# A change to a kernel

A Trainium2 kernel in Tile. Each change is traced through the code before it is run; then its result is given, and at the end why.

## The inputs

From the reference program:

~~~python
kernel_name = 'mk_xattn_seq_d1_seqx_r4_088bf2'
_drawn_inputs = setup_inputs
def setup_inputs(seed: int=0):
    np.random.seed(seed)
    _w = jnp.asarray
    def _rec_inputs():
        import jax
        import jax.numpy as jnp
        _rk = jax.random.key(seed)
        x = -0.000719 + 1.001 * jax.random.normal(jax.random.fold_in(_rk, 1), (8, 112, 320), jnp.float32)
        _lenS = 112 - jax.random.randint(jax.random.fold_in(_rk, 7), (8,), 0, max(1, 112 // 4) + 1, jnp.int32)
        _lenS2 = 375 - jax.random.randint(jax.random.fold_in(_rk, 8), (8,), 0, max(1, 375 // 4) + 1, jnp.int32)
        _ctx_2048P = jax.random.normal(jax.random.fold_in(_rk, 11), (8, 16, 512), jnp.float32)
        _ctx_2048c = jax.random.dirichlet(jax.random.fold_in(_rk, 511), 0.3 * jnp.ones((16,), jnp.float32), (8, 375))
        _ctx_2048t = jnp.einsum('bsk,bkd->bsd', _ctx_2048c, _ctx_2048P)
        _ctx_2048t = _ctx_2048t * jax.lax.rsqrt(jnp.mean(jnp.square(_ctx_2048t)) + 1e-12) * 0.953939
        ctx_2048 = 0.00257118 + 0.99863 * (_ctx_2048t + 0.3 * jax.random.normal(jax.random.fold_in(_rk, 611), (8, 375, 512), jnp.float32))
        fside_S_0 = jax.random.uniform(jax.random.fold_in(_rk, 12), (112,), jnp.float32, 0.0, 0.999706)
        return (x, ctx_2048, fside_S_0)
    x, ctx_2048, fside_S_0 = _rec_inputs()
    def _L0_xattn_setup():
        import jax, jax.numpy as jnp
        import numpy as np
        HEADS = 20
        NUM_TOKENS = 4
        IP_SCALE = 1.0
        SEM_SCALE = 0.5
        RESCALE = 1.0
        EPS = 1e-12
        def _l2norm(x, axis=-1):
            n = jnp.sqrt(jnp.sum(x * x, axis=axis, keepdims=True))
            return x / jnp.maximum(n, EPS)
        key = jax.random.key(seed)
        ks = jax.random.split(key, 10)
        B, S, C = (2, 256, 320)
        T, E = (81, 512)
        inp = {'hidden_states': jax.random.normal(ks[0], (B, S, C), jnp.float32), 'encoder_hidden_states': jax.random.normal(ks[1], (B, T, E), jnp.float32), 'spatial_mask': jax.random.uniform(ks[2], (S,), jnp.float32), 'W_q': jax.random.normal(ks[3], (C, C), jnp.float32) * C ** (-0.5), 'W_k': jax.random.normal(ks[4], (E, C), jnp.float32) * E ** (-0.5), 'W_v': jax.random.normal(ks[5], (E, C), jnp.float32) * E ** (-0.5), 'W_k_ip': jax.random.normal(ks[6], (E, C), jnp.float32) * E ** (-0.5), 'W_v_ip': jax.random.normal(ks[7], (E, C), jnp.float32) * E ** (-0.5), 'W_out': jax.random.normal(ks[8], (C, C), jnp.float32) * C ** (-0.5), 'b_out': jnp.zeros((C,), jnp.float32)}
        return inp
    _L0_xattn_all = _L0_xattn_setup()
    _L0_xattn_in = {k: v for k, v in _L0_xattn_all.items() if k in ('W_q', 'W_k', 'W_v', 'W_k_ip', 'W_v_ip', 'W_out', 'b_out')}
    del _L0_xattn_all
    return {'x': x, 'ctx_2048': ctx_2048, 'fside_S_0': fside_S_0, 'L0_xattn_W_q': _L0_xattn_in['W_q'], 'L0_xattn_W_k': _L0_xattn_in['W_k'], 'L0_xattn_W_v': _L0_xattn_in['W_v'], 'L0_xattn_W_k_ip': _L0_xattn_in['W_k_ip'], 'L0_xattn_W_v_ip': _L0_xattn_in['W_v_ip'], 'L0_xattn_W_out': _L0_xattn_in['W_out'], 'L0_xattn_b_out': _L0_xattn_in['b_out']}
def setup_inputs(seed=0):
    import zlib
    import numpy as np
    out = dict(_drawn_inputs(seed))
    spreads = {'L0_xattn_b_out': (0.0, 0.1)}
    factors = {}
    for name, (base, spread) in spreads.items():
        noise = np.random.default_rng([zlib.crc32(name.encode()), seed]).standard_normal(out[name].shape)
        drawn = base * np.exp(spread * noise) if base else spread * noise
        out[name] = jnp.asarray(drawn.astype(out[name].dtype))
    for name, factor in factors.items():
        out[name] = (out[name] * factor).astype(out[name].dtype)
    return out
~~~

## The kernel

This version passes the check below.

~~~python
from contextlib import ExitStack
import concourse.bass as bass
import concourse.tile as tile
from concourse import mybir
from concourse.masks import make_identity
from concourse._compat import with_exitstack
F32 = mybir.dt.float32
AF = mybir.ActivationFunctionType
ALU = mybir.AluOpType
AX = mybir.AxisListType
HEADS = 20
NIP = 4
SEM_SCALE = 0.5
EPS = 1e-12
@with_exitstack
def kernel_body(
    ctx: ExitStack,
    tc: tile.TileContext,
    x: bass.AP,
    ehs: bass.AP,
    smask: bass.AP,
    w_q: bass.AP,
    w_k: bass.AP,
    w_v: bass.AP,
    w_k_ip: bass.AP,
    w_v_ip: bass.AP,
    w_out: bass.AP,
    b_out: bass.AP,
    out: bass.AP,
):
    nc = tc.nc
    P = 128
    B, S, C = x.shape
    T, E = ehs.shape[1:]
    H = HEADS
    D = C // H
    TT = T - NIP
    NT = (T + P - 1) // P
    TP = NT * P
    NE = E // P
    HC = P // D
    NC = (C + P - 1) // P
    CP = NC * P
    RG = 32
    HN = H * NIP
    VW = NIP + 1 + D
    UW = TT + VW
    UV = UW - D
    SCALE = D ** -0.5
    N = B * NIP
    GROUP = 4
    NG = H // GROUP
    BLK = TP // RG
    QN = P // RG
    WC = [UW - c * P for c in range(NT)]
    OFF = [QN * sum(WC[:c]) for c in range(NT)]
    UCOL = QN * sum(WC)
    GCOL = [sum(UV - k * P for k in range(c)) for c in range(NT + 1)]
    assert (H, D, NC, NT, P) == (20, 16, 3, 3, 128) and RG == 2 * D
    groups = [[i * HC + 2 * a + r for a in range(GROUP)] for i in range(2) for r in range(2)]
    groups.append([2 * HC + a for a in range(GROUP)])
    const = ctx.enter_context(tc.tile_pool(name="const", bufs=1))
    io = ctx.enter_context(tc.tile_pool(name="io", bufs=2))
    work = ctx.enter_context(tc.tile_pool(name="work", bufs=2))
    small = ctx.enter_context(tc.tile_pool(name="small", bufs=3))
    dram = ctx.enter_context(tc.tile_pool(name="dram", bufs=2, space=bass.MemoryType.DRAM))
    ps_qd = ctx.enter_context(tc.tile_pool(name="ps_qd", bufs=4, space=bass.MemoryType.PSUM))
    ps_sc = ctx.enter_context(tc.tile_pool(name="ps_sc", bufs=2, space=bass.MemoryType.PSUM))
    ps_mm = ctx.enter_context(tc.tile_pool(name="ps_mm", bufs=2, space=bass.MemoryType.PSUM))
    def bank(name, spare=False):
        if spare:
            return ps_sc.tile([P, 512], F32, tag="sc", name=name)
        return ps_mm.tile([P, 512], F32, tag="mm", name=name)
    engines = {mybir.EngineType.PE, mybir.EngineType.SP, mybir.EngineType.DVE}
    ctx.enter_context(tc.manual_schedule(engines=engines))
    prologue = ctx.enter_context(ExitStack())
    prologue.enter_context(tc.manual_schedule())
    x_sb = const.tile([S, B, C], F32, tag="x_sb", name="x_sb")
    wq_sb = const.tile([P, NC, CP], F32, tag="wq_sb", name="wq_sb")
    wk_sb = const.tile([P, NE, CP], F32, tag="wk_sb", name="wk_sb")
    wv_sb = const.tile([P, NE, C], F32, tag="wv_sb", name="wv_sb")
    wip = work.tile([P, UCOL], F32, tag="u", name="wip")
    wkip_sb = wip[:, : NE * CP].rearrange("p (e f) -> p e f", f=CP)
    wvip_sb = wip[:, NE * CP : NE * (CP + C)].rearrange("p (e f) -> p e f", f=C)
    wo_sb = const.tile([P, NC, C], F32, tag="wo_sb", name="wo_sb")
    ip_sb = const.tile([N, E], F32, tag="ip_sb", name="ip_sb")
    sm_sb = const.tile([S, 1], F32, tag="sm_sb", name="sm_sb")
    bias_sb = const.tile([S, C], F32, tag="bias_sb", name="bias_sb")
    FULL = C // P
    REST = C - FULL * P
    def load_channels(eng, t, w):
        eng.dma_start(t[:, :FULL, :C], w[: FULL * P, :].rearrange("(i p) f -> p i f", p=P))
        eng.dma_start(t[:REST, FULL, :C], w[FULL * P :, :])
    def load_embed(eng, t, w):
        eng.dma_start(t[:, :, :C], w.rearrange("(e p) f -> p e f", p=P))
    def spread(eng, t):
        v = t[:, :, FULL * P :].rearrange("p k (a r d) -> p k a r d", r=2, d=D)
        for a in (3, 2, 1):
            eng.tensor_copy(v[:, :, a, 0, :], v[:, :, a // 2, a % 2, :])
        eng.memset(v[:, :, :, 1, :], 0.0)
    def load_ctx(b):
        ct = io.tile([P, NT, E], F32, tag="ct", name=f"ct_{b}")
        for c in range(NT):
            rows = min(P, T - c * P)
            some = rows - rows % 16
            nc.sync.dma_start(ct[:some, c, :], ehs[b, c * P : c * P + some, :])
            if some < rows:
                nc.sync.dma_start(ct[some:rows, c, :], ehs[b, c * P + some : c * P + rows, :])
        return ct
    loaded = {0: load_ctx(0)}
    nc.scalar.dma_start(ip_sb, ehs[:, TT:, :])
    nc.scalar.dma_start(x_sb[:, 0, :], x[0])
    load_channels(nc.scalar, wq_sb, w_q)
    load_embed(nc.sync, wk_sb, w_k)
    wv_in = work.tile([P, BLK, P], F32, tag="xgT", name="wv_in")
    wv_in = wv_in.rearrange("p j k -> p (j k)")[:, : NE * C].rearrange("p (e f) -> p e f", f=C)
    load_embed(nc.sync, wv_in, w_v)
    ident = const.tile([P, P], F32, tag="ident", name="ident")
    make_identity(nc, ident)
    nc.gpsimd.memset(wq_sb[REST:, FULL, :], 0.0)
    half = const.tile([P, P], F32, tag="half", name="half")
    nc.gpsimd.memset(half, 1.0)
    for q in range(QN):
        nc.gpsimd.memset(half[q * RG : (q + 1) * RG, q * RG : (q + 1) * RG], 0.5)
    hmask = const.tile([P, HC], F32, tag="hmask", name="hmask")
    nc.vector.tensor_reduce(
        hmask, ident.rearrange("p (h d) -> p h d", d=D), AX.X, ALU.add
    )
    nc.vector.tensor_scalar_mul(hmask, hmask, SCALE)
    emask = const.tile([P, 2], F32, tag="emask", name="emask")
    nc.vector.tensor_reduce(
        emask, hmask.rearrange("p (g r) -> p r g", r=2), AX.X, ALU.add
    )
    ug = const.tile([P, GCOL[NT]], F32, tag="ug", name="ug")
    for c in range(NT):
        nc.gpsimd.memset(ug[:, GCOL[c + 1] - 1 : GCOL[c + 1]], 1.0)
    NX = 2
    x_ring = []
    for i in range(NX):
        xt = const.tile([P, QN, TP], F32, tag=f"xg_{i}", name=f"xg_{i}")
        nc.gpsimd.memset(xt, 0.0)
        x_ring.append(xt)
    attn_ring = []
    for i in range(2):
        attn_ring.append(const.tile([S, CP], F32, tag=f"attn_{i}", name=f"attn_{i}"))
    def more_constants():
        nc.gpsimd.memset(wo_sb[REST:, FULL, :], 0.0)
        for at in attn_ring:
            nc.gpsimd.memset(at[:, C:], 0.0)
    ipT = const.tile([P, NE, N], F32, tag="ipT", name="ipT")
    ipnT = const.tile([P, NE, N], F32, tag="ipnT", name="ipnT")
    kipb = const.tile([P, NC, B, HC, NIP], F32, tag="kipb", name="kipb")
    vipd = dram.tile([N, C], F32, tag="vipd", name="vipd", bufs=1)
    def order_values():
        wv_by = wv_sb.rearrange("p e (a g d) -> p e a g d", g=NG, d=D)
        for i in range(FULL):
            nc.vector.tensor_copy(
                wv_by[:, :, :, 2 * i : 2 * i + 2, :],
                wv_in[:, :, i * P : (i + 1) * P].rearrange("p e (a r d) -> p e a r d", r=2, d=D),
            )
        nc.vector.tensor_copy(
            wv_by[:, :, :, 2 * FULL, :],
            wv_in[:, :, FULL * P :].rearrange("p e (a d) -> p e a d", d=D),
        )
    def normalised_prompts():
        sq = work.tile([N, E], F32, tag="ipn", name="ipsq", bufs=1)
        ss = small.tile([N, 1], F32, tag="ipss", name="ipss", bufs=1)
        nc.vector.tensor_tensor_reduce(
            out=sq, in0=ip_sb, in1=ip_sb, scale=1.0, scalar=0.0, op0=ALU.mult, op1=ALU.add,
            accum_out=ss,
        )
        nc.vector.tensor_scalar_max(ss, ss, EPS * EPS)
        rn = small.tile([N, 1], F32, tag="iprn", name="iprn", bufs=1)
        nc.scalar.activation(rn, ss, AF.Sqrt)
        nc.vector.reciprocal(rn, rn)
        ipn = work.tile([N, E], F32, tag="ipn", name="ipn", bufs=1)
        nc.vector.tensor_scalar(ipn, ip_sb, rn, 0.5, op0=ALU.mult, op1=ALU.mult)
        yield
        for src, dst, n in ((ipn, ipnT, "n"), (ip_sb, ipT, "r")):
            ps = bank(f"ps_ipT{n}")
            for e in range(NE):
                nc.tensor.transpose(
                    ps[:, e * N : (e + 1) * N], src[:, e * P : (e + 1) * P], ident[:N, :N]
                )
            nc.vector.tensor_copy(
                dst, ps[:, : NE * N].rearrange("p (e n) -> p e n", n=N)
            )
        yield
    def prompt_projections():
        for i in range(NC):
            ps = bank(f"ps_kip{i}")
            for e in range(NE):
                nc.tensor.matmul(
                    ps[:, :N],
                    wkip_sb[:, e, i * P : (i + 1) * P],
                    ipT[:, e, :],
                    start=(e == 0),
                    stop=(e == NE - 1),
                )
            kip = work.tile([P, N], F32, tag="kip", name=f"kip_{i}")
            nc.scalar.copy(kip, ps[:, :N])
            nc.vector.tensor_tensor(
                kipb[:, i],
                kip.rearrange("p (b n) -> p b n", n=NIP).unsqueeze(2).to_broadcast([P, B, HC, NIP]),
                hmask.unsqueeze(1).unsqueeze(3).to_broadcast([P, B, HC, NIP]),
                ALU.mult,
            )
            yield
        ps = bank("ps_vip")
        for e in range(NE):
            nc.tensor.matmul(
                ps[:N, :C], ipT[:, e, :], wvip_sb[:, e, :], start=(e == 0), stop=(e == NE - 1)
            )
        vip = work.tile([N, C], F32, tag="vip", name="vip", bufs=1)
        nc.scalar.copy(vip, ps[:N, :C])
        yield
        nc.sync.dma_start(vipd, vip)
        yield
    queries = {}
    pairs = [[0]] + [list(range(b, min(b + 2, B))) for b in range(1, B, 2)]
    def project_queries(bs):
        n = len(bs)
        xT = work.tile([P, NC, 2 * S], F32, tag="xT", name=f"xT_{bs[0]}", bufs=1)
        qT = work.tile([P, NC, 2 * S], F32, tag="qT", name=f"qT_{bs[0]}", bufs=2)
        qm = work.tile([P, NC, 2, 2 * S], F32, tag="qm", name=f"qm_{bs[0]}", bufs=2)
        for j, b in enumerate(bs):
            queries[b] = (qT, qm, j)
        nc.gpsimd.memset(xT[REST:, FULL, :], 0.0)
        for i in range(NC):
            cn = min(P, C - i * P)
            ps = bank(f"ps_x_{bs[0]}_{i}", spare=bs[0] > 1 and i == 0)
            for j, b in enumerate(bs):
                nc.tensor.transpose(
                    ps[:cn, j * S : (j + 1) * S], x_sb[:, b, i * P : i * P + cn], ident[:S, :S]
                )
            nc.scalar.copy(xT[:cn, i, : n * S], ps[:cn, : n * S])
            yield
        for i in range(NC):
            ps = bank(f"ps_q_{bs[0]}_{i}")
            for j in range(NC):
                nc.tensor.matmul(
                    ps[:, : n * S],
                    wq_sb[:, j, i * P : (i + 1) * P],
                    xT[:, j, : n * S],
                    start=(j == 0),
                    stop=(j == NC - 1),
                )
            for r in range(2 if i < FULL else 1):
                nc.vector.tensor_scalar_mul(
                    qm[:, i, r, : n * S], ps[:, : n * S], emask[:, r : r + 1]
                )
            nc.scalar.copy(qT[:, i, : n * S], ps[:, : n * S])
            yield
    st = {}
    def load_next(b):
        if 2 <= b < B:
            loaded[b] = load_ctx(b)
    def begin(b):
        s = st[b] = dict(ct=loaded.pop(b))
        s["ctxT"] = work.tile([P, NE, TP], F32, tag="ctxT", name=f"ctxT_{b}")
        nc.gpsimd.memset(s["ctxT"][:, :, T:], 0.0)
        s["kT"] = work.tile([P, NC, TT], F32, tag="kT", name=f"kT_{b}")
        s["ud"] = dram.tile([P, GCOL[NT]], F32, tag="ud", name=f"ud_{b}")
        s["vext"] = work.tile([P, NT, GROUP, NG, D], F32, tag="vext", name=f"vext_{b}", bufs=1)
        s["vd"] = dram.tile([TP, C], F32, tag="vd", name=f"vd_{b}")
        s["u"] = work.tile([P, UCOL], F32, tag="u", name=f"u_{b}")
        s["vr"] = work.tile([P, BLK, NG, D], F32, tag="vr", name=f"vr_{b}")
        s["ipl"] = work.tile([S, H, NIP], F32, tag="ipl", name=f"ipl_{b}")
        s["ss"] = work.tile([S, H], F32, tag="ss", name=f"ss_{b}")
        s["pvs"] = work.tile([S, H, VW], F32, tag="pvs", name=f"pvs_{b}")
        s["vip"] = work.tile([S, NIP, H, D], F32, tag="vipb", name=f"vip_{b}")
    def region(b, c):
        w = WC[c]
        return st[b]["u"][:, OFF[c] : OFF[c] + QN * w].rearrange("p (q w) -> p q w", w=w)
    def transposed_context(b):
        begin(b)
        s = st[b]
        ct, ctxT = s["ct"], s["ctxT"]
        for c in range(NT):
            rows = min(P, TT - c * P)
            ps = bank(f"ps_c_{b}_{c}", spare=b > 1 and c == 2)
            for e in range(NE):
                nc.tensor.transpose(
                    ps[:, e * P : e * P + rows],
                    ct[:rows, c, e * P : (e + 1) * P],
                    ident[:rows, :rows],
                )
            o = ctxT[:, :, c * P : c * P + rows]
            i = ps.rearrange("p (e t) -> p e t", t=P)[:, :, :rows]
            if c % 2 and b < 2:
                nc.vector.tensor_copy(o, i)
            else:
                nc.scalar.copy(o, i)
            yield
    def gram(b):
        ctxT = st[b]["ctxT"]
        nc.gpsimd.tensor_copy(ctxT[:, :, TT:T], ipnT[:, :, b * NIP : (b + 1) * NIP])
        for c in range(NT):
            t0 = c * P
            k = min(P, TT - t0)
            ps = bank(f"ps_g_{b}_{c}")
            for e in range(NE):
                nc.tensor.matmul(
                    ps[:, : T - t0],
                    ctxT[:, e, t0 : t0 + P],
                    ctxT[:, e, t0:T],
                    start=(e == 0),
                    stop=(e == NE - 1),
                )
            g = ug[:, GCOL[c] : GCOL[c] + T - t0]
            nc.scalar.mul(g, ps[:, : T - t0], 2.0)
            nc.gpsimd.tensor_tensor(g[:, :k], g[:, :k], half[:, :k], ALU.mult)
            yield
    def gram_to_dram(b, c0=0, c1=NT):
        cols = slice(GCOL[c0], GCOL[c1])
        nc.sync.dma_start(st[b]["ud"][:, cols], ug[:, cols])
    def gram_to_groups(b, chunks):
        s = st[b]
        for c in chunks:
            for a in range(GROUP):
                nc.sync.dma_start(
                    region(b, c)[a * RG : (a + 1) * RG, :, : UV - c * P],
                    s["ud"][:, GCOL[c] : GCOL[c + 1]].rearrange("(q i) t -> i q t", i=RG),
                )
    def keys(b):
        s = st[b]
        for i in range(NC):
            ps = bank(f"ps_k_{b}_{i}")
            for e in range(NE):
                nc.tensor.matmul(
                    ps[:, :TT],
                    wk_sb[:, e, i * P : (i + 1) * P],
                    s["ctxT"][:, e, :TT],
                    start=(e == 0),
                    stop=(e == NE - 1),
                )
            nc.scalar.copy(s["kT"][:, i, :], ps[:, :TT])
            yield
    def values(b):
        s = st[b]
        ctxT, vext = s["ctxT"], s["vext"]
        for c in range(NT):
            ps = bank(f"ps_v_{b}_{c}")
            for e in range(NE):
                nc.tensor.matmul(
                    ps[:, :C],
                    ctxT[:, e, c * P : (c + 1) * P],
                    wv_sb[:, e, :],
                    start=(e == 0),
                    stop=(e == NE - 1),
                )
            nc.scalar.copy(vext[:, c].rearrange("p a g d -> p (a g d)"), ps[:, :C])
            yield
    def values_to_dram(b, eng):
        eng.dma_start(
            st[b]["vd"].rearrange("(c p) x -> p c x", p=P),
            st[b]["vext"].rearrange("p c a g d -> p c (a g d)"),
        )
    def values_to_groups(b, eng):
        s = st[b]
        w = NG * D
        for a in range(GROUP):
            eng.dma_start(
                s["vr"][a * RG : (a + 1) * RG].rearrange("p j g d -> p j (g d)"),
                s["vd"][:, a * w : (a + 1) * w].rearrange("(j i) x -> i j x", i=RG),
            )
    def prompt_values(b):
        nc.sync.dma_start(
            st[b]["vip"].rearrange("p n h d -> p (n h d)"),
            vipd[b * NIP : (b + 1) * NIP, :].rearrange("n c -> (n c)").partition_broadcast(S),
        )
    def placed(b, g):
        s = st[b]
        for c in range(NT):
            nc.gpsimd.tensor_copy(
                region(b, c)[:, :, UV - c * P :], s["vr"][:, c * QN : (c + 1) * QN, g, :]
            )
    def prompt_logits(b):
        s = st[b]
        qT, _, j = queries[b]
        ps = bank(f"ps_ip_{b}")
        for i in range(NC):
            heads = slice(0, HC, 1) if i < FULL else slice(0, HC, 2)
            hn = min(HC, H - i * HC)
            nc.tensor.matmul(
                ps[:S, i * HC * NIP : (i * HC + hn) * NIP],
                qT[:, i, j * S : (j + 1) * S],
                kipb[:, i, b, heads, :],
                start=True,
                stop=True,
            )
        nc.scalar.copy(s["ipl"], ps[:S, :HN].rearrange("p (h n) -> p h n", n=NIP))
        yield
    def scores(b, g, a):
        s = st[b]
        _, qm, j = queries[b]
        i, r = g // 2, g % 2
        ps = ps_sc.tile([P, 512], F32, tag="sc", name=f"ps_s_{b}_{g}_{a}")
        nc.tensor.matmul(
            ps[:S, :TT],
            qm[a * RG : (a + 1) * RG, i, r, j * S : (j + 1) * S],
            s["kT"][a * RG : (a + 1) * RG, i, :],
            start=True,
            stop=True,
        )
        s["sc", g, a] = ps
    def probabilities(b, g, a):
        s = st[b]
        ps = s.pop(("sc", g, a))
        nmx = small.tile([S, 1], F32, tag="nmx", name=f"nmx_{b}_{g}_{a}", bufs=4)
        nc.vector.tensor_reduce(nmx, ps[:S, :TT], AX.X, ALU.max, negate=True)
        if a == 0:
            s["p", g] = work.tile([S, GROUP, TT], F32, tag="p", name=f"p_{b}_{g}", bufs=3)
        p = s["p", g][:, a, :]
        nc.scalar.activation(p, ps[:S, :TT], AF.Exp, bias=nmx)
        xg = x_ring[(b * NG + g) % NX]
        nc.sync.dma_start(
            xg[a * RG : a * RG + S // QN, :, :TT], p
        )
    def transposed(b, g):
        xg = x_ring[(b * NG + g) % NX]
        xT = work.tile([P, BLK, P], F32, tag="xgT", name=f"xgT_{b}_{g}")
        nc.vector.transpose(
            xT.rearrange("p j (k q) -> p q j k", q=QN),
            xg.rearrange("p q (j k) -> p q j k", k=RG),
        )
        st[b]["xT", g] = xT
    def multiplied(b, g):
        s = st[b]
        xT = s.pop(("xT", g))
        banks = []
        for a in range(GROUP):
            if b == B - 1 and (g * GROUP + a) % 6 >= 4:
                banks.append(bank(f"ps_qd_{b}_{g}_{a}"))
            else:
                banks.append(ps_qd.tile([P, 512], F32, tag="qd", name=f"ps_qd_{b}_{g}_{a}"))
        for j in range(BLK):
            c, q = j // QN, j % QN
            for a in range(GROUP):
                nc.tensor.matmul(
                    banks[a][:S, j * RG : UW],
                    xT[a * RG : (a + 1) * RG, j, :S],
                    region(b, c)[a * RG : (a + 1) * RG, q, q * RG :],
                    start=(j == 0),
                    stop=(j == BLK - 1),
                )
            yield
        s["qd", g] = banks
    def reduced(b, g):
        s = st[b]
        for a, (h, ps) in enumerate(zip(groups[g], s.pop(("qd", g)))):
            nc.scalar.copy(s["pvs"][:, h, :], ps[:S, TT:UW])
            junk = small.tile([S, TT], F32, tag="junk", name=f"junk_{b}_{h}", bufs=1)
            nc.vector.tensor_tensor_reduce(
                out=junk,
                in0=ps[:S, :TT],
                in1=s["p", g][:, a, :],
                scale=1.0,
                scalar=0.0,
                op0=ALU.mult,
                op1=ALU.add,
                accum_out=s["ss"][:, h : h + 1],
            )
        del s["p", g]
    def finish(b, heads=(0, H), eng=None, late=False):
        s = st[b]
        eng = eng or nc.gpsimd
        h0, h1 = heads
        n = h1 - h0
        part = slice(h0, h1)
        def sm(name):
            return small.tile([S, H], F32, tag=name, name=f"{name}_{b}_{h0}", bufs=2)[:, :n]
        def sm4(name):
            return small.tile([S, H, NIP], F32, tag=name, name=f"{name}_{b}_{h0}", bufs=2)[:, :n]
        def over_ip(t):
            return t.unsqueeze(2).to_broadcast([S, n, NIP])
        pvs = s["pvs"][:, part]
        if not late:
            s["xb"] = work.tile([S, C], F32, tag="xb", name=f"xb_{b}", bufs=1)
            nc.gpsimd.tensor_tensor(s["xb"], x_sb[:, b, :], bias_sb, ALU.add)
        z = sm("z")
        nc.vector.tensor_copy(z, pvs[:, :, NIP])
        z2 = sm("z2")
        nc.vector.scalar_tensor_tensor(z2, z, EPS * EPS, z, ALU.mult, ALU.mult)
        rn = sm("rn")
        nc.vector.tensor_tensor(rn, s["ss"][:, part], z2, ALU.max)
        nc.scalar.activation(rn, rn, AF.Sqrt)
        nc.vector.reciprocal(rn, rn)
        zr = sm("zr")
        nc.vector.reciprocal(zr, z)
        attn = attn_ring[b % 2]
        ah = attn[:, :C].rearrange("p (h d) -> p h d", d=D)[:, part]
        eng.tensor_tensor(
            ah, pvs[:, :, NIP + 1 :], zr.unsqueeze(2).to_broadcast([S, n, D]), ALU.mult
        )
        fu = sm4("fu")
        nc.vector.tensor_tensor(fu, pvs[:, :, :NIP], over_ip(rn), ALU.mult)
        nc.vector.scalar_tensor_tensor(fu, fu, SEM_SCALE, s["ipl"][:, part], ALU.mult, ALU.add)
        mx = sm("mx")
        nc.vector.tensor_reduce(mx, fu, AX.X, ALU.max)
        nc.vector.tensor_tensor(fu, fu, over_ip(mx), ALU.subtract)
        ex = sm4("ex")
        nc.scalar.activation(ex, fu, AF.Exp)
        yield
        sx = sm("sx")
        nc.vector.tensor_reduce(sx, ex, AX.X, ALU.add)
        rx = sm("rx")
        nc.vector.reciprocal(rx, sx)
        nc.vector.tensor_scalar_mul(rx, rx, sm_sb)
        w = sm4("w")
        nc.vector.tensor_tensor(w, ex, over_ip(rx), ALU.mult)
        wv = work.tile([S, NIP, H, D], F32, tag="wv", name=f"wv_{b}_{h0}", bufs=1)[:, :, :n]
        eng.tensor_tensor(
            wv,
            s["vip"][:, :, part],
            w.rearrange("p h n -> p n h").unsqueeze(3).to_broadcast([S, NIP, n, D]),
            ALU.mult,
        )
        eng.tensor_tensor(wv[:, :2], wv[:, :2], wv[:, 2:], ALU.add)
        eng.tensor_tensor(ah, ah, wv[:, 0], ALU.add)
        eng.tensor_tensor(ah, ah, wv[:, 1], ALU.add)
        yield
        i0, i1 = h0 * D // P, -(-h1 * D // P)
        ps = bank(f"ps_a_{b}_{h0}")
        for i in range(i0, i1):
            nc.tensor.transpose(
                ps[:, i * S : (i + 1) * S], attn[:, i * P : (i + 1) * P], ident[:S, :S]
            )
        aT = work.tile([P, NC, S], F32, tag="aT", name=f"aT_{b}_{h0}")
        nc.scalar.copy(
            aT[:, i0:i1], ps[:, i0 * S : i1 * S].rearrange("p (i s) -> p i s", s=S)
        )
        yield
        if not late:
            s["o"] = bank(f"ps_o_{b}", spare=b < B - 1)
        ps = s["o"]
        for i in range(i0, i1):
            nc.tensor.matmul(
                ps[:S, :C], aT[:, i, :], wo_sb[:, i, :], start=(i == 0), stop=(i == NC - 1)
            )
        if h1 < H:
            yield
            return
        ob = work.tile([S, C], F32, tag="ob", name=f"ob_{b}", bufs=1)
        nc.vector.tensor_tensor(ob, ps[:S, :C], s["xb"], ALU.add)
        yield
        nc.sync.dma_start(out[b], ob)
        del st[b]
        yield
    def drain(*gens):
        for gen in gens:
            for _ in gen:
                pass
    LEAD = 2
    steps = [(b, g) for b in range(B) for g in range(NG)]
    gens = {}
    def run(key, make, pieces=1):
        if key not in gens:
            gens[key] = make()
        for _ in range(pieces):
            next(gens[key], None)
    def between(b, g):
        nb = b + 1
        new = nb < B
        later = [bs for bs in pairs if bs[0] == (nb if b == 0 else nb + 1)]
        if g == 0:
            if b == 0:
                run(("pp",), None)
            if new:
                run(("g", nb), lambda: gram(nb), 3)
            if b > 0:
                run(("f", b - 1), lambda: finish(b - 1))
        if g == 1:
            if new:
                run(("v", nb), lambda: values(nb), 2)
            run(("t", b), lambda: prompt_logits(b))
            if b > 0:
                run(("f", b - 1), None)
        if g == 2 and new:
            run(("v", nb), None)
            run(("k", nb), lambda: keys(nb))
        if g == 3:
            if new:
                run(("k", nb), None, 2)
            if b > 0:
                run(("f", b - 1), None)
        if g == 4:
            if nb + 1 < B:
                run(("c", nb + 1), lambda: transposed_context(nb + 1), 3)
            if b > 0:
                run(("f", b - 1), None)
        if b == 0 and g in (1, 2) or b > 0 and g == 4:
            for bs in later:
                run(("q", bs[0]), lambda: project_queries(bs), 3 if b == 0 else 6)
    prompts = normalised_prompts()
    context = transposed_context(0)
    products = gram(0)
    next(prompts)
    next(context)
    next(context)
    next(prompts)
    next(context)
    order_values()
    for c in range(NT):
        next(products)
        gram_to_dram(0, c, c + 1)
    load_embed(nc.sync, wkip_sb, w_k_ip)
    loaded[1] = load_ctx(1)
    spread(nc.gpsimd, wq_sb)
    spread(nc.gpsimd, wk_sb)
    drain(project_queries(pairs[0]))
    run(("k", 0), lambda: keys(0))
    gram_to_groups(0, range(NT))
    for a in (0, 1):
        scores(0, 0, a)
        probabilities(0, 0, a)
    run(("v", 0), lambda: values(0))
    for a in (2, 3):
        scores(0, 0, a)
        probabilities(0, 0, a)
    run(("v", 0), None, 2)
    values_to_dram(0, nc.scalar)
    for a in (0, 1):
        scores(0, 1, a)
        probabilities(0, 1, a)
    run(("k", 0), None)
    for a in (2, 3):
        scores(0, 1, a)
        probabilities(0, 1, a)
    values_to_groups(0, nc.scalar)
    transposed(0, 0)
    run(("k", 0), None)
    spread(nc.gpsimd, wkip_sb)
    load_embed(nc.sync, wvip_sb, w_v_ip)
    nc.sync.dma_start(x_sb[:, 1:5, :], x[1:5].rearrange("b s c -> s b c"))
    load_channels(nc.sync, wo_sb, w_out)
    nc.sync.dma_start(sm_sb, smask.unsqueeze(1))
    nc.sync.dma_start(bias_sb, b_out.partition_broadcast(S))
    nc.sync.dma_start(x_sb[:, 5:, :], x[5:].rearrange("b s c -> s b c"))
    drain(transposed_context(1))
    run(("pp",), prompt_projections, 3)
    placed(0, 0)
    more_constants()
    prologue.close()
    for n, (b, g) in enumerate(steps):
        coming = steps[n + LEAD] if n + LEAD < len(steps) else None
        for j, _ in enumerate(multiplied(b, g)):
            at = {0: (0, 1), 4: (2, 3)}.get(j, ())
            for a in at if coming else ():
                scores(*coming, a)
                probabilities(*coming, a)
            if j == 2 and n + 1 < len(steps):
                transposed(*steps[n + 1])
        reduced(b, g)
        if n + 1 < len(steps):
            placed(*steps[n + 1])
        new = b + 1 < B
        if g == 0 and b > 1:
            run(("f", b - 2), None)
        if new:
            if g == 1:
                gram_to_dram(b + 1)
                load_next(b + 2)
            elif g == 2:
                gram_to_groups(b + 1, (0, 1))
            elif g == 3:
                gram_to_groups(b + 1, (2,))
                values_to_dram(b + 1, nc.sync)
        if g == 1 and b == 0:
            run(("pp",), None)
        if g == 2:
            prompt_values(b)
        between(b, g)
        if g == 3 and new:
            values_to_groups(b + 1, nc.sync)
        if g == 3 and not new:
            first = finish(b, (0, FULL * HC))
            next(first)
            next(first)
    run(("f", B - 2), None)
    drain(first)
    drain(finish(B - 1, (FULL * HC, H), nc.vector, late=True))
_INS = [
    "x",
    "ctx_2048",
    "fside_S_0",
    "L0_xattn_W_q",
    "L0_xattn_W_k",
    "L0_xattn_W_v",
    "L0_xattn_W_k_ip",
    "L0_xattn_W_v_ip",
    "L0_xattn_W_out",
    "L0_xattn_b_out",
]
_OUTS = [((8, 112, 320), "float32")]
def kernel(**inputs):
    import numpy as _np
    import concourse.bacc as _bacc
    import concourse.tile as _tile
    from concourse import mybir as _mybir
    from concourse.bass_utils import run_bass_kernel_spmd as _run
    nc = _bacc.Bacc("TRN2", target_bir_lowering=False, num_devices=1)
    arrays, args = {}, []
    for name in _INS:
        a = _np.ascontiguousarray(inputs[name])
        arrays[f"in_{name}_dram"] = a
        args.append(
            nc.dram_tensor(
                f"in_{name}_dram", a.shape, _mybir.dt.from_np(a.dtype), kind="ExternalInput"
            ).ap()
        )
    for i, (shape, dtype) in enumerate(_OUTS):
        dt = _mybir.dt.from_np(_np.dtype(dtype))
        args.append(nc.dram_tensor(f"out_{i}_dram", shape, dt, kind="ExternalOutput").ap())
    with _tile.TileContext(nc) as tc:
        kernel_body(tc, *args)
    r = _run(nc, [arrays], core_ids=[0])
    got = tuple(r.results[0][f"out_{i}_dram"] for i in range(len(_OUTS)))
    return got[0]
~~~

## The check

Each version is built for the chip and then run in the instruction-level simulator with its race detector on. The run must end, and the outputs must be finite and agree with the reference within bounds. A version can fail by a data race, a semaphore race, a deadlock, NaN or inf, wrong values, a read of memory that it has not written, or a refusal by the build. The simulator fills memory that was never written with NaN and refuses most reads of bytes that still belong to an earlier tile. Tile gives a tile its slot at its first write; tiles of one tag take their slots in the order in which the code first writes them, while other ready work may be reordered; a deadlock over slots is found when the kernel is built.

## Change 1, to the kernel above

~~~diff
--- before.py
+++ after.py
@@ -420,10 +420,15 @@
     def transposed(b, g):
         xg = x_ring[(b * NG + g) % NX]
         xT = work.tile([P, BLK, P], F32, tag="xgT", name=f"xgT_{b}_{g}")
-        nc.vector.transpose(
-            xT.rearrange("p j (k q) -> p q j k", q=QN),
-            xg.rearrange("p q (j k) -> p q j k", k=RG),
-        )
+        rows = xT.rearrange("p j (k q) -> p q j k", q=QN)
+        blocks = xg.rearrange("p q (j k) -> p q j k", k=RG)
+        if b == B - 1 and g > 0:
+            xq = work.tile([P, NE, TP], F32, tag="ctxT", name=f"xq_{b}_{g}")
+            xq = xq.rearrange("p e t -> p (e t)").rearrange("p (q j k) -> p q j k", q=QN, k=RG)
+            nc.vector.transpose(xq, blocks)
+            nc.scalar.copy(rows, xq)
+        else:
+            nc.vector.transpose(rows, blocks)
         st[b]["xT", g] = xT
     def multiplied(b, g):
         s = st[b]
@@ -462,7 +467,7 @@
                 accum_out=s["ss"][:, h : h + 1],
             )
         del s["p", g]
-    def finish(b, heads=(0, H), eng=None, late=False):
+    def finish(b, heads=(0, H), eng=None):
         s = st[b]
         eng = eng or nc.gpsimd
         h0, h1 = heads
@@ -474,25 +479,24 @@
             return small.tile([S, H, NIP], F32, tag=name, name=f"{name}_{b}_{h0}", bufs=2)[:, :n]
         def over_ip(t):
             return t.unsqueeze(2).to_broadcast([S, n, NIP])
+        def over_d(t):
+            return t.unsqueeze(2).to_broadcast([S, n, D])
         pvs = s["pvs"][:, part]
-        if not late:
+        z = pvs[:, :, NIP]
+        if h0 == 0:
             s["xb"] = work.tile([S, C], F32, tag="xb", name=f"xb_{b}", bufs=1)
             nc.gpsimd.tensor_tensor(s["xb"], x_sb[:, b, :], bias_sb, ALU.add)
-        z = sm("z")
-        nc.vector.tensor_copy(z, pvs[:, :, NIP])
         z2 = sm("z2")
         nc.vector.scalar_tensor_tensor(z2, z, EPS * EPS, z, ALU.mult, ALU.mult)
+        zr = sm("zr")
+        nc.vector.reciprocal(zr, z)
+        attn = attn_ring[b % 2]
+        ah = attn[:, :C].rearrange("p (h d) -> p h d", d=D)[:, part]
+        eng.tensor_tensor(ah, pvs[:, :, NIP + 1 :], over_d(zr), ALU.mult)
         rn = sm("rn")
         nc.vector.tensor_tensor(rn, s["ss"][:, part], z2, ALU.max)
         nc.scalar.activation(rn, rn, AF.Sqrt)
         nc.vector.reciprocal(rn, rn)
-        zr = sm("zr")
-        nc.vector.reciprocal(zr, z)
-        attn = attn_ring[b % 2]
-        ah = attn[:, :C].rearrange("p (h d) -> p h d", d=D)[:, part]
-        eng.tensor_tensor(
-            ah, pvs[:, :, NIP + 1 :], zr.unsqueeze(2).to_broadcast([S, n, D]), ALU.mult
-        )
         fu = sm4("fu")
         nc.vector.tensor_tensor(fu, pvs[:, :, :NIP], over_ip(rn), ALU.mult)
         nc.vector.scalar_tensor_tensor(fu, fu, SEM_SCALE, s["ipl"][:, part], ALU.mult, ALU.add)
@@ -506,9 +510,8 @@
         nc.vector.tensor_reduce(sx, ex, AX.X, ALU.add)
         rx = sm("rx")
         nc.vector.reciprocal(rx, sx)
-        nc.vector.tensor_scalar_mul(rx, rx, sm_sb)
         w = sm4("w")
-        nc.vector.tensor_tensor(w, ex, over_ip(rx), ALU.mult)
+        nc.vector.scalar_tensor_tensor(w, ex, sm_sb, over_ip(rx), ALU.mult, ALU.mult)
         wv = work.tile([S, NIP, H, D], F32, tag="wv", name=f"wv_{b}_{h0}", bufs=1)[:, :, :n]
         eng.tensor_tensor(
             wv,
@@ -531,7 +534,7 @@
             aT[:, i0:i1], ps[:, i0 * S : i1 * S].rearrange("p (i s) -> p i s", s=S)
         )
         yield
-        if not late:
+        if h0 == 0:
             s["o"] = bank(f"ps_o_{b}", spare=b < B - 1)
         ps = s["o"]
         for i in range(i0, i1):
@@ -642,7 +645,11 @@
     placed(0, 0)
     more_constants()
     prologue.close()
+    parts = [finish(B - 1, (i * HC, (i + 1) * HC)) for i in range(FULL)]
+    tail = ctx.enter_context(ExitStack())
     for n, (b, g) in enumerate(steps):
+        if n == len(steps) - 1:
+            tail.enter_context(tc.manual_schedule())
         coming = steps[n + LEAD] if n + LEAD < len(steps) else None
         for j, _ in enumerate(multiplied(b, g)):
             at = {0: (0, 1), 4: (2, 3)}.get(j, ())
@@ -666,6 +673,9 @@
             elif g == 3:
                 gram_to_groups(b + 1, (2,))
                 values_to_dram(b + 1, nc.sync)
+        if not new and g in (2, 3):
+            next(parts[g - 2])
+            next(parts[g - 2])
         if g == 1 and b == 0:
             run(("pp",), None)
         if g == 2:
@@ -673,13 +683,11 @@
         between(b, g)
         if g == 3 and new:
             values_to_groups(b + 1, nc.sync)
-        if g == 3 and not new:
-            first = finish(b, (0, FULL * HC))
-            next(first)
-            next(first)
     run(("f", B - 2), None)
-    drain(first)
-    drain(finish(B - 1, (FULL * HC, H), nc.vector, late=True))
+    drain(parts[0])
+    last = finish(B - 1, (FULL * HC, H), nc.vector)
+    next(last)
+    drain(parts[1], last)
 _INS = [
     "x",
     "ctx_2048",
~~~

### Trace

1. Hunks in order.
 - `transposed`: for `b == B - 1 and g > 0`, a tile `xq` from tag "ctxT" (work, 2 slots) takes the DVE transpose, and `nc.scalar.copy(rows, xq)` moves it to `xT` (tag "xgT").
 - `finish` signature: `late` goes.
 - `finish` first piece: `z` becomes a view of `pvs`, the copy into tag "z" goes, `over_d` is added, `zr` and `ah` move up, and `xb` is made when `h0 == 0`.
 - `finish` second piece: `rx` times `sm_sb` is folded into one `scalar_tensor_tensor` writing `w`.
 - `finish` fourth piece: `ps_o` is taken when `h0 == 0`.
 - Main loop: `parts` holds two generators for batch 7, heads 0 to 7 and 8 to 15; a full manual schedule starts at the last step.
 - Main loop: at g of 2 and 3 of the last batch, two `next` calls on `parts[g - 2]`, ahead of `prompt_values(b)`.
 - Tail: `first` goes; `parts[0]`, one piece of `last`, then `parts[1]` and `last` are drained.

2. `xq` shape. NE = 512 // 128 = 4 and TP = 384, so the tile holds 1536 floats per partition. The view `"p (q j k)"` has q = 4, k = 32, hence j = 12: 4 × 12 × 32 = 1536. `rows` and `blocks` are both [128, 4, 12, 32], so the copy matches element for element. All operands are in SBUF and fp32, legal on both engines. Closed.

3. Does `xq` evict a live context? "ctxT" has two slots, last held by `ctxT_6` and `ctxT_7`. `xq_7_1` is first written at step (7, 0). The readers of `ctxT_7` are `gram(7)` at (6, 0), `values(7)` at (6, 1) and (6, 2), and `keys(7)` at (6, 2) and (6, 3). `run(("k", nb), None, 2)` ends the last of them. `xq_7_3` waits for the ACT copy of `xq_7_1`, which needs only an "xgT" slot; that slot is freed by `multiplied` of an earlier group. No cycle. Closed.

4. Arithmetic of `finish`. `z` is `pvs[:, :, NIP]`, shape [112, n], stepped by VW = 21 elements; its bytes are written by `nc.scalar.copy(s["pvs"][:, h, :], ...)`. In `scalar_tensor_tensor(w, ex, sm_sb, over_ip(rx), ALU.mult, ALU.mult)`, `sm_sb` is a [112, 1] fp32 pointer scalar, and every input starts at partition 0. The Trainium skill's VectorE page warns of two SBUF inputs that start in different quadrants; that does not arise here. The value is ex · sm · rx, the same product in another association. Closed.

5. Which heads are ready when the parts begin? HC = 8. `groups[0]` is 0, 2, 4, 6 and `groups[1]` is 1, 3, 5, 7, so after `reduced(7, 1)` heads 0 to 7 have `pvs` and `ss`. Part 0 runs after `reduced(7, 2)`. Heads 8 to 15 are done by `reduced(7, 3)`, just ahead of part 1. `s["ipl"]` comes from `prompt_logits(7)`, run by `between(7, 1)`, which is a full step earlier. The generators exist before `st[7]`, but a generator body starts only at its first `next`. Those reads are covered.

6. What else does the second piece read? Between the first and second yield stands the following read.
 `eng.tensor_tensor(wv, s["vip"][:, :, part], ...)`
 `s["vip"]` is `vip_7`, named in `begin(7)` by `work.tile(..., tag="vipb", ...)`. Naming a tile writes nothing. Its only writer is `prompt_values(b)`:
 `nc.sync.dma_start(st[b]["vip"].rearrange(...), vipd[...].partition_broadcast(S))`.
 Is that traced before the read?

7. Loop by hand for earlier batches. For b = 0, `prompt_values(0)` is at (0, 2), and `finish(0)` starts in `between(1, 0)`; its second piece is at (1, 1). Middle: `vip_4` is written at (4, 2) and read at (5, 1). `vip_6` is written at (6, 2) and read at (7, 1). All writes precede their reads.

8. Loop by hand for (7, 2): `new` is False and g is 2. The body runs in this order: `multiplied`, `reduced(7, 2)`, `placed(7, 3)`, then `if not new and g in (2, 3):` with `next(parts[0])` twice, and only then `if g == 2: prompt_values(b)`. The first `next` stops after `nc.scalar.activation(ex, fu, AF.Exp)`. The second goes on through `sx`, `rx`, `w` and the `wv` multiply that reads `vip_7[:, :, 0:8]`, and stops at the yield after `ah`. So the GpSimd read of `vip_7` is traced ahead of the DMA that first writes it. The removed code had called `next(first)` at (7, 3), after the write at (7, 2).

9. Can the later DMA be made to come first? Dependences follow the order of tracing: a read followed by a write is write-after-read, so the DMA would wait for the read, not the reverse. Since a tile gets its slot at its first write, at the read `vip_7` has no slot of its own; the two "vipb" slots last held `vip_5` and `vip_6`. There is no earlier write of `vip_7` under any name. The read is therefore of bytes never written, or of bytes belonging to another tile, on every schedule.

10. Part 1 at (7, 3) reads `vip_7[:, :, 8:16]` after the DMA at (7, 2), and `last` reads heads 16 to 19 later still. Only part 0 is affected.

11. Slot of `xb` (one buffer). `xb_7` is first written by GpSimd, traced at (7, 2), while `ob_6` reads `xb_6` at (7, 4). Does that close a cycle? `ob_6` waits for `ps_o_6`, hence for `aT_6` and for GpSimd work on `ah` traced at (7, 1), ahead of the `xb_7` add. No DVE instruction in parts 0 or 1 before `ob_6` waits for GpSimd work behind that add: `w_7_8` needs `w_6` free, and its reader is `wv_6` at (7, 1). Only `w_7_16` needs a reader from part 0, and it is traced after `ob_6`. Closed.

12. PSUM in the tail. `ps_o_7` is taken in part 0 and held through `stop=(i == NC - 1)` in `last`. The mm tag has two slots; `ps_a_7_8` and `ps_a_7_16` share the other in turn, given that slots come from a free pool. The flags are `start` at i = 0 (part 0), neither at i = 1 (part 1), `stop` at i = 2 (`last`). No other matmul writes that bank meanwhile. This holds.

13. Weighing. Steps 2 to 5, 11 and 12 close. Steps 8 and 9 give one fault that no schedule avoids: heads 0 to 7 of the last batch use prompt values before `prompt_values(7)` has written them. It should show as a read of unwritten or foreign bytes. A build that stops on a tile without a slot is the lesser alternative, and NaN in the output would follow only if the read itself were allowed.

Verdict before the run: it reads memory that it has not written, or goes out of bounds (chance of passing: 3 in 100).

### Result

The version read memory that it had not written, or went out of bounds.

~~~text
RuntimeError: Attempt to read data for sbuf tensor vip_7_4264 (id: 502) accessed memory that's potentially conflicting with
  - vip_5_2968 (line 271, id: 353)
~~~

## Trying a fix

Step 8 of the trace found it: vip_7 in the message is the batch 7 prompt tile, and vip_5, made at line 271, still holds the vipb slot read. A repair must trace `prompt_values(7)` before the second `next(parts[0])`; part 1 is already covered.

~~~diff
--- before.py
+++ after.py
@@ -674,11 +674,11 @@
                 gram_to_groups(b + 1, (2,))
                 values_to_dram(b + 1, nc.sync)
-        if not new and g in (2, 3):
-            next(parts[g - 2])
-            next(parts[g - 2])
         if g == 1 and b == 0:
             run(("pp",), None)
         if g == 2:
             prompt_values(b)
+        if not new and g in (2, 3):
+            next(parts[g - 2])
+            next(parts[g - 2])
         between(b, g)
         if g == 3 and new:
~~~

The DMA into `vip_7` now precedes the `wv` multiply, so that read waits for it. Its slot comes from `vip_5`, last read by `finish(5)` at (6, 1), and no SP instruction changes place. The remaining risk is a hidden slot deadlock: `xb_7` is traced before `ob_6` reads `xb_6`, with `placed(7, 4)` between them on GpSimd. GpSimd is free to reorder there, so passing is likely. Chance of passing: 88 in 100.

The patched version passed the check.

The pass confirms that tracing `prompt_values(7)` ahead of the `next` calls clears the refused read and that no slot deadlock lay behind it; the patched version was not run on a chip. The patch cures the fault. The added order is only the write before read that the `wv` multiply needs, and no part of the change is given up. The DMA and that multiply still fall in one step. No other place needs mending.

## Why change 1 failed

The deciding rule comes from the code's order together with the check: a tile must be written before a multiply such as this one reads it, and most reads of bytes that still belong to an earlier tile are refused. Before the change, the passing kernel first called `next(first)` at (7, 3), after the DMA at (7, 2).

The result on a chip would be wrong too (not run): nothing loads batch 7's prompt values before the multiply, so heads 0 to 7 would take stale bytes, likely batch 5's values.

The trace in hindsight. Step 8 decided it, and step 9 drew the right consequence: the read had no earlier write to wait for.

One clause of step 11 is false: `w_7_16` is not the only tile that needs a GpSimd reader from part 0. `zr_7_16` needs one as well, because tag "zr" also has two buffers and the multiply into `ah` reads `zr_7_0`; it too is traced after `ob_6`, so this does not change the outcome of the step.

Step 11 tested only the DVE instructions of the parts; it left out `reduced(7, 4)`, which waits through PE for `placed(7, 4)` on GpSimd, traced after the `xb_7` add. Step 12 rested on slots coming from a free pool. The patched version keeps both arrangements and passed, so neither ends in a deadlock there, and the stopped build that step 13 named as an alternative did not occur.

To carry over. When a generator's pieces are moved earlier in a software pipeline, list every tile each piece reads and check, at the last batch as well as the middle ones, that the call which first writes that tile is traced before it.
